# Masked graph attention layer with shared and top-2 routed expert FFN

A Trainium2 kernel in raw Bass, and a series of changes to it. Each change is traced through the code, then its result is given.

The kernel runs phase after phase, each in a block with one instruction stream per engine, ordered by semaphores. attention_phase handles 32 groups of four tiles: it normalises, attends under the adjacency mask, keeps the residual in x_res and fp16 split rows in x_rows, and fills slots_dram with blank rows carrying an out-of-range pair number. router_phase gives each of the 32768 token-expert pairs a slot; shared_phase runs the shared expert while gpsimd scatters the pair rows into slots_dram. routed_phase takes slots_dram in 72 units of 512 rows with four buffers: sync loads, PE transposes and multiplies, vector scales, and gpsimd scatters results to pairs_dram by pair number. combine_phase adds the two weighted results per token to x_res and stores the output.

## The inputs

The reference program's inputs, by name, type and shape:

~~~text
x: float32 [128, 128, 128]
adj: float32 [128, 128, 128]
L0_gnn_Wq: float32 [128, 128]
L0_gnn_bq: float32 [128]
L0_gnn_Wk: float32 [128, 128]
L0_gnn_bk: float32 [128]
L0_gnn_Wv: float32 [128, 128]
L0_gnn_bv: float32 [128]
L0_gnn_Wo: float32 [128, 128]
L0_gnn_bo: float32 [128]
L0_ffn_Wr: float32 [128, 8]
L0_ffn_W1s: float32 [128, 512]
L0_ffn_b1s: float32 [512]
L0_ffn_W2s: float32 [512, 128]
L0_ffn_b2s: float32 [128]
L0_ffn_W1p: float32 [8, 128, 512]
L0_ffn_b1p: float32 [8, 512]
L0_ffn_W2p: float32 [8, 512, 128]
L0_ffn_b2p: float32 [8, 128]
~~~

## The kernel

This version passes the check below. Parts that the changes do not touch are left out, as marked.

~~~python
from contextlib import ExitStack
import concourse.bass as bass
from concourse import mybir
ALU = mybir.AluOpType
ACT = mybir.ActivationFunctionType
AX_X = mybir.AxisListType.X
F32 = mybir.dt.float32
U32 = mybir.dt.uint32
I32 = mybir.dt.int32
F16 = mybir.dt.float16
BF16 = mybir.dt.bfloat16
P = 128
NT = 128
GT = 4
NG = NT // GT
H = 8
HD = 16
VW = HD + 1
NEG = -9000000000000000.0
EPS = 1e-5
E = 8
EA = E + 1
FC = 4
F = FC * P
TOP = 2
SHARED = E
UT = GT * P
NU = TOP * NT * P // UT + E
ROW = P + 2
XS = 64.0
WS = 64.0
HS = 16.0
def attention_phase(nc, ctx, d, x_res, x_rows, logits, xT_dram, slots_dram):
    def sb(name, shape, dt=F32):
        return ctx.enter_context(nc.sbuf_tensor(name, shape, dt))
    def ps(name, shape, dt=F32):
        return ctx.enter_context(nc.psum_tensor(name, shape, dt))
    def sem(name):
        return ctx.enter_context(nc.semaphore(name))
    ident = sb("ident", [P, P])
    ident16 = sb("ident16", [P, P], F16)
    identb = sb("identb", [P, P], BF16)
    ones = sb("ones", [P, P])
    wq, wk, wv, wo = (sb(n, [P, P]) for n in ("wq", "wk", "wv", "wo"))
    wr = sb("wr", [P, E])
    wr64 = sb("wr64", [P, E])
    wr16 = sb("wr16", [P, 2, E], F16)
    cols = sb("cols", [P, 3])
    parity = sb("parity", [P, 2])
    no_pair = sb("no_pair", [P, 1], U32)
    qb = sb("qb", [P, 1])
    kb = sb("kb", [P, 2])
    bv_mat = sb("bv_mat", [P, P])
    bo_rows = sb("bo_rows", [P, P])
    out_bias = sb("out_bias", [P, P])
    adj = sb("adj", [P, 2, GT, P])
    negmask = sb("negmask", [P, 2, GT, P], BF16)
    xn = sb("xn", [P, GT, P])
    xnT = sb("xnT", [P, GT * P])
    QT = sb("QT", [P, 2, GT * P])
    KT = sb("KT", [P, 2, 2, GT * P])
    V = sb("V", [P, 2, GT, H, VW])
    probs = sb("probs", [P, 2, H, P])
    probsT = sb("probsT", [P, H, P])
    attn = sb("attn", [P, GT, H, HD])
    attnT = sb("attnT", [P, GT * P])
    xc = sb("xc", [P, GT, P])
    xc2 = sb("xc2", [P, GT, P])
    xs2 = sb("xs2", [P, GT, P])
    x16 = sb("x16", [P, GT, 2, P], F16)
    xT = sb("xT", [P, 2, 2, GT * P], F16)
    blank = sb("blank", [P, ROW], U32)
    bn1 = sb("bn1", [P, GT, 6])
    mv1 = sb("mv1", [P, 2, GT, 2])
# ... lines 75 to 84 left out
    S = ps("S", [P, 4, 512])
    PT = ps("PT", [P, H, P])
    PV = ps("PV", [P, 512])
# ... lines 88 to 100 left out
    def wait(eng, name, count):
        if not (isinstance(count, int) and count <= 0):
            eng.wait_ge(s[name], count)
    def set_up(eng, g):
        if not isinstance(g, int):
            eng.wait_ge(prep, 4)
    def has(g, off=0, n=NG):
        return not isinstance(g, int) or 0 <= g - off < n
    M0_ORDER = [("xT", -1, "xT_sb"), ("Q", -1, "q_sb"), ("K", -1, "k_sb"), ("V", -1, "v_sb"),
                ("x2T", 2, "x2T_sb"), ("aT", 1, "aT_sb"), ("lg", 2, "lg_sb"), ("out", 1, "x2_done")]
    def m0_free(pe, task, g):
        at = [t[0] for t in M0_ORDER].index(task)
        while True:
            at -= 1
            if at < 0:
                at, g = len(M0_ORDER) - 1, g - 1
                if isinstance(g, int) and g < -1:
                    return
            _, off, emptied = M0_ORDER[at]
            if has(g, off):
                wait(pe, emptied, g - off + 1)
                return
    blank_ready = sem("blank_ready")
    slots_blank = sem("slots_blank")
    xT_stored = [sem("xT_stored0"), sem("xT_stored1")]
    NCONST = 12
    nc_block = ctx.enter_context(nc.Block())
    @nc_block.sync
    def _(sp):
        for dst, src in ((ident[:], d["ident"]), (parity[:], d["parity"]), (wq[:], d["Wq"]), (wk[:], d["Wk"]),
                         (wv[:], d["Wv"]), (wo[:], d["Wo"]), (wr[:], d["Wr"]),
                         (cols[:, 0:1], d["bq"].unsqueeze(1)), (cols[:, 1:2], d["bk"].unsqueeze(1)),
                         (cols[:, 2:3], d["bv"].unsqueeze(1)),
                         (bo_rows[:], d["bo"].unsqueeze(0).to_broadcast([P, P])),
                         (no_pair[:], d["no_pair"])):
            sp.dma_start(dst, src).then_inc(consts, 16)
        sp.wait_ge(blank_ready, 2)
        for n in range(0, NU, NU // 8):
            sp.dma_start(slots_dram[bass.ds(n * GT * P, NU // 8 * GT * P), :].rearrange("(j p) c -> p j c", p=P),
                         blank[:].unsqueeze(1).to_broadcast([P, NU // 8 * GT, ROW])).then_inc(slots_blank, 16)
        def load(g, q):
            wait(sp, "mask_ready", g - 1)
            sp.dma_start(x_res[:, bass.ds(g * GT, GT), :],
                         d["x"][bass.ds(g * GT, GT)].rearrange("b t c -> t b c")).then_inc(loaded[q], 16)
            sp.dma_start(adj[:, q], d["adj"][bass.ds(g * GT, GT)].rearrange("b t c -> t b c")).then_inc(loaded[q], 16)
        def store_xT(g, q):
            wait(sp, "x2T_sb", g + 1)
            sp.dma_start(xT_dram[bass.ds(g, 1)].rearrange("o p a t -> p o a t"),
                         xT[:, q].unsqueeze(1)).then_inc(xT_stored[q], 16)
        load(0, 0)
        load(1, 1)
        load(2, 0)
        load(3, 1)
        with sp.Fori(2, NG // 2) as r:
            load(2 * r, 0)
            load(2 * r + 1, 1)
            store_xT(2 * r - 4, 0)
            store_xT(2 * r - 3, 1)
        for g in range(NG - 4, NG):
            store_xT(g, g % 2)
        sp.wait_ge(slots_blank, 16 * 8)
        sp.wait_ge(xT_stored[0], 16 * NG // 2)
        sp.wait_ge(xT_stored[1], 16 * NG // 2)
    def pair_blocks(eng, step):
        step(-1, 1)
        step(0, 0)
        step(1, 1)
        with eng.Fori(1, NG // 2 - 1) as r:
            step(2 * r, 0)
            step(2 * r + 1, 1)
        step(NG - 2, 0)
        step(NG - 1, 1)
        step(NG, 0)
        step(NG + 1, 1)
    @nc_block.gpsimd
    def _(pool):
        pool.wait_ge(consts, 16 * NCONST)
        pool.memset(ones[:], 1.0).then_inc(prep, 1)
        pool.memset(V[:, :, :, :, HD:VW], 1.0).then_inc(prep, 1)
        pool.memset(half[:], -0.5)
        pool.memset(blank[:, 0:P], 0)
        pool.memset(blank[:, P + 1:ROW], 0).then_inc(blank_ready, 1)
        pool.tensor_copy(blank[:, P:P + 1], no_pair[:]).then_inc(blank_ready, 1)
        pool.tensor_copy(ident16[:], ident[:]).then_inc(prep, 1)
        pool.tensor_copy(identb[:], ident[:]).then_inc(prep, 1)
        def norm1(g, q):
            wait(pool, "ln1_stats", g + 1)
            wait(pool, "xT_ps", g)
            pool.tensor_tensor(rs1[:, q], ve1[:, q], half[:], ALU.pow).then_inc(s["rs1_done"], 1)
            xg = x_res[:, bass.ds(g * GT, GT), :]
            pool.wait_ge(s["rs1_done"], 1)
            pool.tensor_tensor(xc[:], xg, mv1[:, q, :, 0:1].to_broadcast([P, GT, P]),
                               ALU.subtract).then_inc(s["xc1_done"], 1)
            wait(pool, "rs1_done", g + 1)
            wait(pool, "xc1_done", g + 1)
            pool.tensor_tensor(xn[:], xc[:], rs1[:, q].unsqueeze(2).to_broadcast([P, GT, P]),
                               ALU.mult).then_inc(s["xn_ready"], 1)
            set_up(pool, g)
            wait(pool, "xn_ready", g + 1)
            if isinstance(g, int) and g == 0:
                pool.wait_ge(prep, 11)
            pool.tensor_tensor(xg, xg, out_bias[:].unsqueeze(1).to_broadcast([P, GT, P]),
                               ALU.add).then_inc(s["bias_added"], 1)
        def split(g):
            wait(pool, "ln2_stats", g + 1)
            wait(pool, "rows_kept", g)
            pool.tensor_tensor(rs2s[:], ve2[:], half[:], ALU.pow).then_inc(s["rs2_done"], 1)
            pool.tensor_tensor(xc2[:], x_res[:, bass.ds(g * GT, GT), :], mv2[:, :, 0:1].to_broadcast([P, GT, P]),
                               ALU.subtract).then_inc(s["xc2_done"], 1)
            wait(pool, "rs2_done", g + 1)
            wait(pool, "xc2_done", g + 1)
            pool.tensor_tensor(xs2[:], xc2[:], rs2s[:].unsqueeze(2).to_broadcast([P, GT, P]),
                               ALU.mult).then_inc(s["xs2_done"], 1)
            set_up(pool, g)
            wait(pool, "x2T_ps", g)
# ... lines 216 to 220 left out
            wait(pool, "split_done", g + 1)
            pool.tensor_copy(x_rows[:, bass.ds(g * GT, GT), :], x16[:].rearrange("p j a c -> p j (a c)"))\
                .then_inc(s["rows_kept"], 1)
        def step(g, q):
            if isinstance(g, int) and g == -1:
                norm1(0, 0)
            if has(g, -2):
                norm1(g + 2, q)
            if has(g, 2):
                split(g - 2)
        pair_blocks(pool, step)
    @nc_block.vector
    def _(dve):
        dve.wait_ge(consts, 16 * NCONST)
        dve.wait_ge(prep, 4)
        dve.tensor_scalar(wr64[:], wr[:], WS, None, ALU.mult).then_inc(prep, 1)
        dve.tensor_scalar(bv_mat[:], ones[:], cols[:, 2:3], None, ALU.mult).then_inc(prep, 1)
        dve.tensor_scalar(qb[:], cols[:, 0:1], 0.25, None, ALU.mult).then_inc(prep, 1)
        dve.tensor_scalar(kb[:], parity[:], cols[:, 1:2], None, ALU.mult).then_inc(prep, 1)
        dve.wait_ge(prep, 8)
        dve.tensor_copy(wr16[:, 0], wr64[:]).then_inc(prep, 1)
# ... lines 242 to 245 left out
        def stats1(g, q):
# ... lines 247 to 253 left out
            wait(dve, "bn1_done", g + 1)
            if not isinstance(g, int):
                dve.memset(turn[:], 0.0)
            for j in range(GT):
                last = dve.bn_aggr(mv1[:, q, j, :], bn1[:, j, :])
            last.then_inc(s["aggr1"], 1)
            wait(dve, "aggr1", g + 1)
            dve.tensor_scalar(ve1[:, q], mv1[:, q, :, 1], EPS, None, ALU.add).then_inc(s["ln1_stats"], 1)
        def mask(g, q):
            dve.wait_ge(loaded[q], (g // 2 + 1) * 32 if isinstance(g, int) else (g - q) * 16 + 32)
            wait(dve, "s_ps", (g - 1) * GT if isinstance(g, int) else g * GT - GT)
            dve.tensor_scalar(negmask[:, q], adj[:, q], 0.0, NEG, ALU.is_le, ALU.mult).then_inc(s["mask_ready"], 1)
        def residual_and_stats2(g):
            wait(dve, "out_ps", g + 1)
            wait(dve, "bias_added", g + 1)
            xg = x_res[:, bass.ds(g * GT, GT), :]
            dve.tensor_tensor(xg, M0[:, :].rearrange("p (j c) -> p j c", j=GT), xg, ALU.add).then_inc(s["x2_done"], 1)
            set_up(dve, g)
# ... lines 272 to 282 left out
            wait(dve, "aggr2", g + 1)
            dve.tensor_scalar(ve2[:], mv2[:, :, 1], EPS, 1.0 / (XS * XS), ALU.add, ALU.mult).then_inc(s["ln2_stats"], 1)
        def normalise(t, j):
            wait(dve, "pv_ps", t + 1)
            wait(dve, "norm_done", t)
            dve.reciprocal(rden[:], PVh[:, :, HD]).then_inc(s["rec_done"], 1)
            wait(dve, "rec_done", t + 1)
            if j == 0:
                wait(dve, "aT_ps", t // GT if isinstance(t, int) else t * 0 + t_group(t))
            dve.tensor_tensor(attn[:, j], PVh[:, :, 0:HD], rden[:].unsqueeze(2).to_broadcast([P, H, HD]),
                              ALU.mult).then_inc(s["norm_done"], 1)
        group_now = [0]
        def t_group(t):
            return group_now[0]
        def softmax_shift(t, b):
            wait(dve, "s_ps", t + 1)
            wait(dve, "sub_done", t)
            dve.tensor_reduce(smax[:].rearrange("p (r e) -> p r e", e=2), S_heads, AX_X, ALU.max).then_inc(s["max_done"], 1)
            wait(dve, "max_done", t + 1)
            wait(dve, "pt_ps", t - 1)
            dve.tensor_tensor(probs[:, b].rearrange("p (r e) k -> p r e k", e=2), S_heads,
                              smax[:].rearrange("p (r e) -> p r e", e=2).unsqueeze(3).to_broadcast([P, 4, 2, P]),
                              ALU.subtract).then_inc(s["sub_done"], 1)
        def step(g, q):
# ... lines 307 to 326 left out
    def _(act):
        act.wait_ge(prep, 8)
        def evac(task, g, q):
# ... lines 330 to 347 left out
            elif task == "x2T":
                wait(act, "x2T_ps", g + 1)
                if not isinstance(g, int) or g >= 2:
                    act.wait_ge(xT_stored[q], g * 8 if q == 0 else (g - 1) * 8)
                act.activation(xT[:, q], M16, ACT.Copy).then_inc(s["x2T_sb"], 1)
            elif task == "lg":
                set_up(act, g)
                wait(act, "lg_ps", g + 1)
                act.activation(logits[:, bass.ds(g * GT, GT), :], M0[:, 0:GT * E].rearrange("p (j e) -> p j e", e=E),
                               ACT.Copy, scale=1.0 / (XS * WS)).then_inc(s["lg_sb"], 1)
        def slot_tasks(g, q, j):
            a, b = {0: (("xT", g + 1, 1 - q), ("Q", g + 1, 1 - q)), 1: (("K", g + 1, 1 - q), ("V", g + 1, 1 - q)),
                    2: (("x2T", g - 2, q), ("aT", g - 1, 1 - q)), 3: (("lg", g - 2, q), None)}[j]
            return a, b
# ... lines 362 to 464 left out
def router_phase(nc, ctx, d, logits, mask, pair_weight, pair_slot, unit_expert):
    def sb(name, shape, dt=F32):
        return ctx.enter_context(nc.sbuf_tensor(name, shape, dt))
    def sem(name):
        return ctx.enter_context(nc.semaphore(name))
# ... lines 470 to 487 left out
    totals = ctx.enter_context(nc.psum_tensor("totals", [P, 2, E], F32))
# ... lines 489 to 491 left out
    def wide(v):
        return v.unsqueeze(2).to_broadcast([P, NT, E])
    def over_tiles(v):
        return v.unsqueeze(1).to_broadcast([P, NT, E])
    @block.sync
    def _(sp):
        sp.dma_start(rank_key[:], d["rank_key"].unsqueeze(0).to_broadcast([P, E])).then_inc(loaded, 16)
        sp.dma_start(before[:], d["before"]).then_inc(loaded, 16)
        sp.dma_start(unit_ids[:], d["unit-ids"].unsqueeze(0)).then_inc(loaded, 16)
    @block.scalar
    def _(act):
        act.wait_ge(diff_ready, 1)
        act.activation(e2[:], diff[:], ACT.Exp).then_inc(exp2_ready, 1)
    @block.tensor
    def _(pe):
        pe.wait_ge(counts_ready, 1)
        pe.matmul(totals[:, 0], before[:], run_b[:, NT - 1, :], start=True, stop=True)
        pe.matmul(totals[:, 1], all_ones[:], run_b[:, NT - 1, :], start=True, stop=True).then_inc(totals_ready, 1)
# ... lines 510 to 512 left out
        def then(ins):
            steps[0] += 1
            ins.then_inc(routed, 1)
            dve.wait_ge(routed, steps[0])
# ... lines 517 to 567 left out
class Ffn:
    def __init__(self, nc, ctx, x_rows):
        def sb(name, shape, dt=F32):
            return ctx.enter_context(nc.sbuf_tensor(name, shape, dt))
        def ps(name, shape, dt=F32):
            return ctx.enter_context(nc.psum_tensor(name, shape, dt))
# ... lines 574 to 585 left out
    def semaphores(self, nc, ctx, kind):
        def sem(name):
            return ctx.enter_context(nc.semaphore(f"{name}_{kind}"))
        self.xT_ready = [sem("xT_ready0"), sem("xT_ready1")]
        self.z_ps, self.gelu_done, self.hi_done, self.lo_done = sem("z_ps"), sem("gelu"), sem("hhi"), sem("hlo")
        self.y_ps, self.y_read, self.took_wait = sem("y_ps"), sem("y_read"), sem("took_wait")
    def take_wait(self, pool, n):
        if not (isinstance(n, int) and n == 0):
            pool.wait_ge(self.took_wait, n)
        pool.tensor_tensor(self.turn_pool[:, 0:1], self.turn_pool[:, 1:2], self.turn_pool[:, 1:2],
                           ALU.add).then_inc(self.took_wait, 1)
    def hidden(self, pe, u, e, b):
        for c in range(FC):
            if not (isinstance(u, int) and u == 0):
                pe.wait_ge(self.gelu_done, u * FC + (c + 1 - FC))
            for n, (k, m) in enumerate(((0, 0), (0, 1), (1, 0))):
                mm = pe.matmul(self.Z[:, c], self.w1[:, k, :, c * P:(c + 1) * P][:, e, :], self.xT[:, b, m],
                               start=n == 0, stop=n == 2)
            mm.then_inc(self.z_ps, 1)
    def output(self, pe, u, e, b):
        pe.wait_ge(self.lo_done, u * FC + FC)
        if not (isinstance(u, int) and u < 2):
            pe.wait_ge(self.y_read, u - 1)
        for j in range(GT):
            for c in range(FC):
                for n, (k, m) in enumerate(((0, 0), (0, 1), (1, 0))):
                    mm = pe.matmul(self.Y[:, b, j], self.h16[:, b, k, c, j * P:(j + 1) * P], self.w2[:, m, e, c],
                                   start=c == 0 and n == 0, stop=c == FC - 1 and n == 2)
        mm.then_inc(self.y_ps, 1)
    def activate(self, act, u, e, b):
        def hi(c):
            act.wait_ge(self.gelu_done, u * FC + c + 1)
            if c == 0 and not (isinstance(u, int) and u < 2):
                act.wait_ge(self.y_ps, u - 1)
            act.activation(self.h16[:, b, 0, c], self.hid[:, c], ACT.Copy, scale=HS).then_inc(self.hi_done, 1)
# ... lines 621 to 631 left out
    def lows(self, dve, u, b):
        for c in range(FC):
            dve.wait_ge(self.hi_done, u * FC + c + 1)
            dve.scalar_tensor_tensor(out=self.h16[:, b, 1, c], in0=self.hid[:, c], scalar=HS,
                                     in1=self.h16[:, b, 0, c], op0=ALU.mult, op1=ALU.subtract).then_inc(self.lo_done, 1)
def shared_phase(nc, ctx, d, f, x_res, x_rows, mask, pair_slot, xT_dram, slots_dram):
    def sb(name, shape, dt=F32):
        return ctx.enter_context(nc.sbuf_tensor(name, shape, dt))
    def sem(name):
        return ctx.enter_context(nc.semaphore(name))
    rows = sb("rows", [P, TOP * GT, ROW], U32)
    row_slot = sb("row_slot", [P, TOP * GT], U32)
    pair_ids = sb("pair_ids", [P, NT, TOP], U32)
    identc = sb("identc", [P, P])
    b1_rows = sb("b1_rows", [EA * FC, P])
    b2 = sb("b2", [EA, P])
    mask_u = sb("mask_u", [P, GT, EA])
    maskT = sb("maskT", [EA, UT])
    f.semaphores(nc, ctx, "s")
    w_loaded = [sem(f"w_loaded{i}") for i in range(FC)]
# ... lines 652 to 655 left out
    turn_set = sem("turn_set")
    row_sent = [sem(f"row_sent{i}") for i in range(TOP * GT)]
    block = ctx.enter_context(nc.Block())
    U = NG
# ... lines 660 to 663 left out
    def _(sp):
# ... lines 665 to 667 left out
        sp.dma_start(b2[0:E], d["b2p"]).then_inc(c_loaded, 16)
        sp.dma_start(b2[E:EA], d["b2s"].unsqueeze(0)).then_inc(c_loaded, 16)
        sp.dma_start(pair_ids[:], d["pair-ids"]).then_inc(c_loaded, 16)
        for n, src in enumerate(w_src):
# ... lines 672 to 676 left out
        def load(u, b):
            if not (isinstance(u, int) and u < 2):
                sp.wait_ge(f.z_ps, u * FC - FC)
            sp.dma_start(f.xT[:, b].unsqueeze(1), xT_dram[bass.ds(u, 1)].rearrange("o p a t -> p o a t"))\
                .then_inc(f.xT_ready[b], 16)
        load(0, 0)
# ... lines 683 to 687 left out
    def _(pool):
        def send(u):
            for n in range(TOP * GT):
                if n % TOP == 0:
                    pool.wait_ge(rows_ready, u * GT + n // TOP + 1)
                    f.take_wait(pool, u * GT + n // TOP)
                pool.indirect_dma_start(slots_dram, bass.IndirectOffsetOnAxis(ap=row_slot[:, n:n + 1], axis=0),
                                        rows[:, n], None).then_inc(row_sent[n], 16)
        pool.memset(f.turn_pool[:], 0.0).then_inc(turn_set, 1)
        pool.wait_ge(turn_set, 1)
        send(0)
        with pool.Fori(1, U) as u:
            send(u)
        for n in range(TOP * GT):
            pool.wait_ge(row_sent[n], 16 * U)
    @block.tensor
    def _(pe):
# ... lines 705 to 707 left out
        pe.wait_ge(w_split, len(w_src))
        def unit(u, b):
            pe.wait_ge(mask_copied, u + 1)
            if not (isinstance(u, int) and u == 0):
                pe.wait_ge(mt_sb, u)
            for j in range(GT):
                mm = pe.transpose(f.B6[0:EA, j * P:(j + 1) * P], mask_u[:, j], identc[:])
            mm.then_inc(mt_ps, 1)
            pe.wait_ge(f.xT_ready[b], u * 8 + 16 if b == 0 else u * 8 + 8)
            f.hidden(pe, u, SHARED, b)
            pe.wait_ge(mt_sb, u + 1)
            if not (isinstance(u, int) and u == 0):
                pe.wait_ge(bias_done, u)
            for j in range(GT):
                mm = pe.matmul(f.B7[:, j * P:(j + 1) * P], maskT[:, j * P:(j + 1) * P], b2[:], start=True, stop=True)
            mm.then_inc(bias_ps, 1)
            if not (isinstance(u, int) and u == 0):
                f.output(pe, u - 1, SHARED, 1 - b)
        unit(0, 0)
        unit(1, 1)
        unit(2, 0)
        unit(3, 1)
        with pe.Fori(2, U // 2) as r:
            unit(2 * r, 0)
            unit(2 * r + 1, 1)
        f.output(pe, U - 1, SHARED, 1)
    @block.scalar
    def _(act):
        act.wait_ge(b1_ps, 1)
        act.activation(f.b1[:].rearrange("p e c -> p (e c)"), f.B6[:, 0:EA * FC], ACT.Copy).then_inc(b1_sb, 1)
        def unit(u, b):
            act.wait_ge(mt_ps, u + 1)
            if not (isinstance(u, int) and u == 0):
                act.wait_ge(bias_ps, u)
            act.activation(maskT[:], f.B6[0:EA, :], ACT.Copy).then_inc(mt_sb, 1)
            f.activate(act, u, SHARED, b)
        unit(0, 0)
        unit(1, 1)
        with act.Fori(1, U // 2) as r:
            unit(2 * r, 0)
            unit(2 * r + 1, 1)
    @block.vector
    def _(dve):
        dve.wait_ge(c_loaded, 16 * 6)
        for n in range(len(w_src)):
            st = f.hid[:, n % FC]
            hi, lo = (f.w1[:, k, n] if n < EA else f.w2[:, k, n - EA].rearrange("p c d -> p (c d)") for k in range(2))
            dve.wait_ge(w_loaded[n % FC], 16 * (n // FC + 1))
            dve.tensor_scalar(hi, st, WS, None, ALU.mult).then_inc(w_hi, 1)
            dve.wait_ge(w_hi, n + 1)
            dve.scalar_tensor_tensor(out=lo, in0=st, scalar=WS, in1=hi, op0=ALU.mult,
                                     op1=ALU.subtract).then_inc(w_split, 1)
        def copy(dst, src):
            return dve.tensor_scalar(dst, src, 1.0, None, ALU.mult)
        def stage_rows(u, j):
            for k in range(TOP):
                n = j * TOP + k
                if not (isinstance(u, int) and u == 0):
                    dve.wait_ge(row_sent[n], u * 16)
                t = bass.ds(u * GT + j, 1)
                copy(rows[:, n:n + 1, 0:P].bitcast(F16), x_rows[:, t, :])
                copy(rows[:, n, P:P + 1], pair_ids[:, t, k])
                ins = copy(row_slot[:, n:n + 1], pair_slot[:, t, k])
            ins.then_inc(rows_ready, 1)
        def mask_copy(u):
            if not (isinstance(u, int) and u == 0):
                dve.wait_ge(mt_ps, u)
            copy(mask_u[:], mask[:, bass.ds(u * GT, GT), :]).then_inc(mask_copied, 1)
        def bias_add(u):
            dve.wait_ge(bias_ps, u + 1)
            xg = x_res[:, bass.ds(u * GT, GT), :]
            dve.tensor_tensor(xg, f.B7[:, :].rearrange("p (j c) -> p j c", j=GT), xg, ALU.add).then_inc(bias_done, 1)
        def add(u, b):
            dve.wait_ge(f.y_ps, u + 1)
            dve.wait_ge(bias_done, u + 1)
            xg = x_res[:, bass.ds(u * GT, GT), :].rearrange("p j c -> p (j c)")
            dve.scalar_tensor_tensor(out=xg, in0=f.Y[:, b].rearrange("p j c -> p (j c)"), scalar=1.0 / (HS * WS),
                                     in1=xg, op0=ALU.mult, op1=ALU.add).then_inc(f.y_read, 1)
        def unit(u, b):
            mask_copy(u)
            stage_rows(u, 0)
            stage_rows(u, 1)
            f.lows(dve, u, b)
            bias_add(u)
            stage_rows(u, 2)
            stage_rows(u, 3)
            if not (isinstance(u, int) and u == 0):
                add(u - 1, 1 - b)
        dve.memset(rows[:, :, P + 1:ROW], 0)
        unit(0, 0)
        unit(1, 1)
        with dve.Fori(1, U // 2) as r:
            unit(2 * r, 0)
            unit(2 * r + 1, 1)
        add(U - 1, 1)
def routed_phase(nc, ctx, d, f, x_rows, unit_expert, slots_dram, pairs_dram):
    def sem(name):
        return ctx.enter_context(nc.semaphore(name))
    f.semaphores(nc, ctx, "r")
    spare = x_rows[:, :, :].rearrange("p t c -> p (t c)")
    NIN = 4
    slot_rows = [spare[:, 2 * n * GT * ROW:2 * (n + 1) * GT * ROW].bitcast(U32).rearrange("p (j c) -> p j c", c=ROW)
                 for n in range(NIN)]
    at = 2 * NIN * GT * ROW
    y_sb = [spare[:, at + n * 2 * UT:at + (n + 1) * 2 * UT].bitcast(F32).rearrange("p (j c) -> p j c", c=P)
            for n in range(NIN)]
    at += NIN * 2 * UT
    ident16 = spare[:, at:at + P]
    loaded = [sem(f"slots_in{n}") for n in range(NIN)]
    sent = [sem(f"y_sent{n}") for n in range(NIN)]
    id_loaded, id_ready, t_ps, t_sb = sem("id_loaded"), sem("id_ready"), sem("t_ps"), sem("t_sb")
    block = ctx.enter_context(nc.Block())
    U = NU
    T16 = f.B6[:, :].bitcast(F16).rearrange("p (a t) -> p a t", a=2)
    def quads(eng, unit):
        for u in range(NIN):
            unit(u, u)
        with eng.Fori(1, U // NIN - 1) as r:
            for n in range(NIN):
                unit(NIN * r + n, n)
        for n in range(NIN):
            unit(U - NIN + n, n)
    def turns(u, n):
        return (u - n) * (16 // NIN)
    def early(u, n=0):
        return isinstance(u, int) and u < n
    @block.sync
    def _(sp):
        sp.dma_start(f.hid[:, 0, 0:P], d["ident"]).then_inc(id_loaded, 16)
        def load(u, n):
            if not early(u, NIN):
                sp.wait_ge(sent[n], turns(u, n) * GT)
            sp.dma_start(slot_rows[n], slots_dram[bass.ds(u * UT, UT), :].rearrange("(j p) c -> p j c", p=P))\
                .then_inc(loaded[n], 16)
        quads(sp, load)
    @block.gpsimd
    def _(pool):
        def send(u, n):
            pool.wait_ge(f.y_read, u + 1)
            f.take_wait(pool, u)
            for j in range(GT):
                pool.indirect_dma_start(
                    pairs_dram,
                    bass.IndirectOffsetOnAxis(ap=slot_rows[n][:, j, P:P + 1], axis=0),
                    y_sb[n][:, j], None,
                    bounds_check=TOP * NT * P - 1, oob_is_err=False).then_inc(sent[n], 16)
        quads(pool, send)
        for n in range(NIN):
            pool.wait_ge(sent[n], 16 * GT * U // NIN)
    @block.tensor
    def _(pe):
        pe.wait_ge(id_ready, 1)
        experts = {}
        def turn(u, n):
            pe.wait_ge(loaded[n], turns(u, n) + 16)
            if not early(u, 1):
                pe.wait_ge(t_sb, u)
            for part in range(2):
                for j in range(GT):
                    mm = pe.transpose(T16[:, part, j * P:(j + 1) * P], slot_rows[n][:, j, part * P // 2:(part + 1) * P // 2].bitcast(F16),
                                      ident16)
            mm.then_inc(t_ps, 1)
        def expert(u):
            return pe.value_load(unit_expert[0:1, bass.ds(u, 1)], min_val=0, max_val=E - 1)
        turn(0, 0)
        def unit(u, n):
            if not (isinstance(u, int) and u == U - 1):
                turn(u + 1, (n + 1) % NIN)
            pe.wait_ge(t_sb, u + 1)
            f.hidden(pe, u, expert(u), n % 2)
            if not early(u, 1):
                f.output(pe, u - 1, expert(u - 1), 1 - n % 2)
        quads(pe, unit)
        f.output(pe, U - 1, expert(U - 1), 1)
    @block.scalar
    def _(act):
        def unit(u, n):
            e = act.value_load(unit_expert[0:1, bass.ds(u, 1)], min_val=0, max_val=E - 1)
            f.activate(act, u, e, n % 2)
        quads(act, unit)
    @block.vector
    def _(dve):
        dve.wait_ge(id_loaded, 16)
        dve.tensor_copy(ident16, f.hid[:, 0, 0:P]).then_inc(id_ready, 1)
        dve.wait_ge(id_ready, 1)
        def keep_xT(u, n):
            dve.wait_ge(t_ps, u + 1)
            if not early(u, 2):
                dve.wait_ge(f.z_ps, u * FC - FC)
            dve.tensor_copy(f.xT[:, n % 2], T16).then_inc(t_sb, 1)
        def keep_y(u, n):
            dve.wait_ge(f.y_ps, u + 1)
            if not early(u, NIN):
                dve.wait_ge(sent[n], turns(u, n) * GT)
            dve.tensor_scalar(y_sb[n], f.Y[:, n % 2], 1.0 / (HS * WS), None, ALU.mult).then_inc(f.y_read, 1)
        keep_xT(0, 0)
        def unit(u, n):
            if not (isinstance(u, int) and u == U - 1):
                keep_xT(u + 1, (n + 1) % NIN)
            f.lows(dve, u, n % 2)
            if not early(u, 1):
                keep_y(u - 1, (n - 1) % NIN)
        quads(dve, unit)
        keep_y(U - 1, NIN - 1)
def combine_phase(nc, ctx, x_res, pair_weight, pairs_dram, out):
    def sem(name):
        return ctx.enter_context(nc.semaphore(name))
    CT = 8
    NB = 3
    y = ctx.enter_context(nc.sbuf_tensor("y_pairs", [P, NB, TOP, CT, P], F32))
    loaded = [sem(f"pairs_in{n}") for n in range(NB)]
    first_added, both_added, stored = sem("first_added"), sem("both_added"), sem("stored")
    block = ctx.enter_context(nc.Block())
    steps = NT // CT
    pairs = pairs_dram[0:TOP * NT * P, :].rearrange("(k t p) c -> p k t c", k=TOP, p=P)
    @block.sync
    def _(sp):
        for i in range(steps):
            if i >= NB:
                sp.wait_ge(both_added, i - NB + 1)
            for k in range(TOP):
                sp.dma_start(y[:, i % NB, k], pairs[:, k, i * CT:(i + 1) * CT, :]).then_inc(loaded[i % NB], 16)
    @block.scalar
    def _(act):
        for i in range(steps):
            act.wait_ge(both_added, i + 1)
            act.dma_start(out[i * CT:(i + 1) * CT].rearrange("b t c -> t b c"),
                          x_res[:, i * CT:(i + 1) * CT, :]).then_inc(stored, 16)
        act.wait_ge(stored, 16 * steps)
    @block.vector
    def _(dve):
        for i in range(steps):
            dve.wait_ge(loaded[i % NB], 16 * TOP * (i // NB + 1))
            for k in range(TOP):
                if k:
                    dve.wait_ge(first_added, i + 1)
                for t in range(CT):
                    xt = x_res[:, i * CT + t, :]
                    ins = dve.scalar_tensor_tensor(out=xt, in0=y[:, i % NB, k, t],
                                                   scalar=pair_weight[:, i * CT + t, k:k + 1], in1=xt,
                                                   op0=ALU.mult, op1=ALU.add)
                ins.then_inc(both_added if k else first_added, 1)
def build(nc, d, out):
    xT_dram = nc.dram_tensor("xT_dram", (NG, P, 2, UT), F16).ap()
    slots_dram = nc.dram_tensor("slots_dram", (NU * UT, ROW), U32).ap()
    pairs_dram = nc.dram_tensor("pairs_dram", (TOP * NT * P, P), F32).ap()
    with ExitStack() as whole:
        def sb(name, shape, dt=F32, ctx=whole):
            return ctx.enter_context(nc.sbuf_tensor(name, shape, dt))
        x_res = sb("x_res", [P, NT, P])
        pair_weight = sb("pair_weight", [P, NT, TOP])
        with ExitStack() as mid:
            mask = sb("mask", [P, NT, EA], ctx=mid)
            pair_slot = sb("pair_slot", [P, NT, TOP], U32, ctx=mid)
            unit_expert = sb("unit_expert", [1, NU], I32, ctx=mid)
            x_rows = sb("x_rows", [P, NT, 2 * P], F16, ctx=mid)
            with ExitStack() as route:
                logits = sb("logits", [P, NT, E], ctx=route)
                with ExitStack() as ctx:
                    attention_phase(nc, ctx, d, x_res, x_rows, logits, xT_dram, slots_dram)
                with ExitStack() as ctx:
                    router_phase(nc, ctx, d, logits, mask, pair_weight, pair_slot, unit_expert)
            f = Ffn(nc, mid, x_rows)
            with ExitStack() as ctx:
                shared_phase(nc, ctx, d, f, x_res, x_rows, mask, pair_slot, xT_dram, slots_dram)
            with ExitStack() as ctx:
                routed_phase(nc, ctx, d, f, x_rows, unit_expert, slots_dram, pairs_dram)
        with ExitStack() as ctx:
            combine_phase(nc, ctx, x_res, pair_weight, pairs_dram, out)
_INS = ["x", "adj"] + ["L0_gnn_" + n for n in ("Wq", "bq", "Wk", "bk", "Wv", "bv", "Wo", "bo")] + \
       ["L0_ffn_" + n for n in ("Wr", "W1s", "b1s", "W2s", "b2s", "W1p", "b1p", "W2p", "b2p")]
def kernel(**inputs):
    import numpy as _np
    import concourse.bacc as _bacc
    from concourse import mybir as _mybir
    from concourse.bass_utils import run_bass_kernel_spmd as _run
    nc = _bacc.Bacc("TRN2", target_bir_lowering=False, num_devices=1)
    arrays = {n: _np.ascontiguousarray(inputs[n]) for n in _INS}
    arrays["ident"] = _np.eye(P, dtype=_np.float32)
    even = (_np.arange(P) % 32 < HD).astype(_np.float32)
    arrays["parity"] = _np.stack([even, 1 - even], 1)
    arrays["before"] = _np.triu(_np.ones((P, P), _np.float32), 1)
    arrays["unit-ids"] = _np.arange(NU, dtype=_np.float32)
    pair = (_np.arange(NT)[None, :, None] * P + _np.arange(P)[:, None, None]
            + _np.arange(TOP)[None, None, :] * NT * P)
    arrays["pair-ids"] = pair.astype(_np.uint32)
    arrays["no_pair"] = _np.full((P, 1), TOP * NT * P, _np.uint32)
    arrays["rank_key"] = (E - _np.arange(E)).astype(_np.float32)
    fed, d = {}, {}
    for name, a in arrays.items():
        fed[f"in_{name}_dram"] = a
        d[name.split("_")[-1] if name in _INS else name] = nc.dram_tensor(
            f"in_{name}_dram", a.shape, _mybir.dt.from_np(a.dtype), kind="ExternalInput").ap()
    out = nc.dram_tensor("out_0_dram", (NT, P, P), _mybir.dt.float32, kind="ExternalOutput").ap()
    build(nc, d, out)
    r = _run(nc, [fed], core_ids=[0])
    return r.results[0]["out_0_dram"]
~~~

## The check

Each version is built for the chip and then run in the instruction-level simulator with its race detector on. The run must end, and the outputs must be finite and agree with the reference within bounds. A version can fail by a data race (a PSUM bank conflict among them), a semaphore race, a deadlock, NaN or inf, wrong values, a read of memory that it has not written, or a refusal by the build. The simulator fills memory that was never written with NaN and refuses most reads of bytes that still belong to an earlier tile.

## Change 1, to the kernel above

~~~diff
--- before.py
+++ after.py
@@ -47,7 +47,7 @@
     wr16 = sb("wr16", [P, 2, E], F16)
     cols = sb("cols", [P, 3])
     parity = sb("parity", [P, 2])
-    no_pair = sb("no_pair", [P, 1], U32)
+    spare_rows = sb("spare_rows", [P, 1], U32)
     qb = sb("qb", [P, 1])
     kb = sb("kb", [P, 2])
     bv_mat = sb("bv_mat", [P, P])
@@ -132,7 +132,7 @@
                          (cols[:, 0:1], d["bq"].unsqueeze(1)), (cols[:, 1:2], d["bk"].unsqueeze(1)),
                          (cols[:, 2:3], d["bv"].unsqueeze(1)),
                          (bo_rows[:], d["bo"].unsqueeze(0).to_broadcast([P, P])),
-                         (no_pair[:], d["no_pair"])):
+                         (spare_rows[:], d["spare_rows"])):
             sp.dma_start(dst, src).then_inc(consts, 16)
         sp.wait_ge(blank_ready, 2)
         for n in range(0, NU, NU // 8):
@@ -180,7 +180,7 @@
         pool.memset(half[:], -0.5)
         pool.memset(blank[:, 0:P], 0)
         pool.memset(blank[:, P + 1:ROW], 0).then_inc(blank_ready, 1)
-        pool.tensor_copy(blank[:, P:P + 1], no_pair[:]).then_inc(blank_ready, 1)
+        pool.tensor_copy(blank[:, P:P + 1], spare_rows[:]).then_inc(blank_ready, 1)
         pool.tensor_copy(ident16[:], ident[:]).then_inc(prep, 1)
         pool.tensor_copy(identb[:], ident[:]).then_inc(prep, 1)
         def norm1(g, q):
@@ -849,8 +849,7 @@
                 pool.indirect_dma_start(
                     pairs_dram,
                     bass.IndirectOffsetOnAxis(ap=slot_rows[n][:, j, P:P + 1], axis=0),
-                    y_sb[n][:, j], None,
-                    bounds_check=TOP * NT * P - 1, oob_is_err=False).then_inc(sent[n], 16)
+                    y_sb[n][:, j], None).then_inc(sent[n], 16)
         quads(pool, send)
         for n in range(NIN):
             pool.wait_ge(sent[n], 16 * GT * U // NIN)
@@ -950,7 +949,7 @@
 def build(nc, d, out):
     xT_dram = nc.dram_tensor("xT_dram", (NG, P, 2, UT), F16).ap()
     slots_dram = nc.dram_tensor("slots_dram", (NU * UT, ROW), U32).ap()
-    pairs_dram = nc.dram_tensor("pairs_dram", (TOP * NT * P, P), F32).ap()
+    pairs_dram = nc.dram_tensor("pairs_dram", (TOP * NT * P + P, P), F32).ap()
     with ExitStack() as whole:
         def sb(name, shape, dt=F32, ctx=whole):
             return ctx.enter_context(nc.sbuf_tensor(name, shape, dt))
@@ -991,7 +990,7 @@
     pair = (_np.arange(NT)[None, :, None] * P + _np.arange(P)[:, None, None]
             + _np.arange(TOP)[None, None, :] * NT * P)
     arrays["pair-ids"] = pair.astype(_np.uint32)
-    arrays["no_pair"] = _np.full((P, 1), TOP * NT * P, _np.uint32)
+    arrays["spare_rows"] = (TOP * NT * P + _np.arange(P)).astype(_np.uint32)[:, None]
     arrays["rank_key"] = (E - _np.arange(E)).astype(_np.float32)
     fed, d = {}, {}
     for name, a in arrays.items():
~~~

The change fills blank slots with per-partition row numbers from spare_rows, lengthens pairs_dram by P rows, and drops the bounds check from the routed scatter. Two things are to be checked: whether every index that send reads from slot_rows names a row inside pairs_dram, and whether writes by different scatters to the same row of pairs_dram are ordered.

`spare_rows` holds 32768 + p on partition p, and `pairs_dram` now has 32768 + 128 = 32896 rows. Pair numbers end at 16384 + 127 * 128 + 127 = 32767. Every index that `send` reads therefore names a row inside `pairs_dram`, and without the bounds check every one is written.

`blank` is broadcast over all columns, so blank rows of partition p carry the same number in every j. The 72 units hold 36864 rows for 32768 pairs, which leaves 4096 blank rows for 128 spare rows. Each unit serves one expert and `NU` adds `E` units for rounding up; the part-filled units can hold at most 8 * 511 = 4088 blanks, so a whole unit is blank too. Any unit with more than 128 blanks repeats a partition in two of its four scatters.

Those four scatters are issued with no wait between them; `y_read` and `take_wait` act once per unit. The Trainium skill's page "DMA: Bandwidth & Descriptors" says one engine's queue does not order two DMAs' writes. Two writes to one row of `pairs_dram` race. `combine_phase` never reads the spare rows, so a chip's output would not suffer.

Verdict: it fails with a data race.

Result: the version failed with a data race.

~~~text
RaceCondition: Single-core race (core 0)
WRITE(pairs_dram) without proper synchronization with prior op WRITE(pairs_dram) that updates y_sent2 to 160, but this WRITE only waited on y_sent2 >= 128. Both are SDMA packets (numbered per (queue, engine) ring, over the whole run, in the order their producers registered them): prior is packet #297 on SWDGE queue 0 (qPoolDynamic) engine 2; current is packet #298 on SWDGE queue 0 (qPoolDynamic) engine 2: same ring (engine 2), but no packet from #297 up to (not including) #298 carries DMB or WB, and a bit on the later packet itself orders nothing before it. Remedy: DMB or WB on the earlier pac [cut]
[cut]
~~~

## Change 2, to the kernel above

This one passes the check and is taken as given; a later change starts from it.

~~~diff
--- before.py
+++ after.py
@@ -147,18 +147,26 @@
             wait(sp, "x2T_sb", g + 1)
             sp.dma_start(xT_dram[bass.ds(g, 1)].rearrange("o p a t -> p o a t"),
                          xT[:, q].unsqueeze(1)).then_inc(xT_stored[q], 16)
+        def blank_slots(unit, n):
+            sp.dma_start(slots_dram[bass.ds(unit * UT, n * UT), :].rearrange("(j p) c -> p j c", p=P),
+                         blank[:].unsqueeze(1).to_broadcast([P, n * GT, ROW])).then_inc(slots_blank, 16)
         load(0, 0)
         load(1, 1)
         load(2, 0)
         load(3, 1)
+        loops = NG // 2 - 2
+        per_loop = NU // loops
+        sp.wait_ge(blank_ready, 2)
+        blank_slots(loops * per_loop, NU - loops * per_loop)
         with sp.Fori(2, NG // 2) as r:
             load(2 * r, 0)
             load(2 * r + 1, 1)
             store_xT(2 * r - 4, 0)
             store_xT(2 * r - 3, 1)
+            blank_slots((r - 2) * per_loop, per_loop)
         for g in range(NG - 4, NG):
             store_xT(g, g % 2)
-        sp.wait_ge(slots_blank, 16 * 8)
+        sp.wait_ge(slots_blank, 16 * (loops + 1))
         sp.wait_ge(xT_stored[0], 16 * NG // 2)
         sp.wait_ge(xT_stored[1], 16 * NG // 2)
     def pair_blocks(eng, step):
@@ -813,6 +821,9 @@
             for n in range(NIN)]
     at += NIN * 2 * UT
     ident16 = spare[:, at:at + P]
+    at += P
+    pair_of = [spare[:, at + n * 2 * GT:at + (n + 1) * 2 * GT].bitcast(U32) for n in range(NIN)]
+    numbers_kept = sem("numbers_kept")
     loaded = [sem(f"slots_in{n}") for n in range(NIN)]
     sent = [sem(f"y_sent{n}") for n in range(NIN)]
     id_loaded, id_ready, t_ps, t_sb = sem("id_loaded"), sem("id_ready"), sem("t_ps"), sem("t_sb")
@@ -836,7 +847,7 @@
         sp.dma_start(f.hid[:, 0, 0:P], d["ident"]).then_inc(id_loaded, 16)
         def load(u, n):
             if not early(u, NIN):
-                sp.wait_ge(sent[n], turns(u, n) * GT)
+                sp.wait_ge(numbers_kept, u + 1 - NIN)
             sp.dma_start(slot_rows[n], slots_dram[bass.ds(u * UT, UT), :].rearrange("(j p) c -> p j c", p=P))\
                 .then_inc(loaded[n], 16)
         quads(sp, load)
@@ -848,7 +859,7 @@
             for j in range(GT):
                 pool.indirect_dma_start(
                     pairs_dram,
-                    bass.IndirectOffsetOnAxis(ap=slot_rows[n][:, j, P:P + 1], axis=0),
+                    bass.IndirectOffsetOnAxis(ap=pair_of[n][:, j:j + 1], axis=0),
                     y_sb[n][:, j], None,
                     bounds_check=TOP * NT * P - 1, oob_is_err=False).then_inc(sent[n], 16)
         quads(pool, send)
@@ -900,11 +911,17 @@
             if not early(u, NIN):
                 dve.wait_ge(sent[n], turns(u, n) * GT)
             dve.tensor_scalar(y_sb[n], f.Y[:, n % 2], 1.0 / (HS * WS), None, ALU.mult).then_inc(f.y_read, 1)
+        def keep_numbers(u, n):
+            dve.wait_ge(t_sb, u + 1)
+            if not early(u, NIN):
+                dve.wait_ge(sent[n], turns(u, n) * GT)
+            dve.tensor_scalar(pair_of[n], slot_rows[n][:, :, P], 1.0, None, ALU.mult).then_inc(numbers_kept, 1)
         keep_xT(0, 0)
         def unit(u, n):
             if not (isinstance(u, int) and u == U - 1):
                 keep_xT(u + 1, (n + 1) % NIN)
             f.lows(dve, u, n % 2)
+            keep_numbers(u, n)
             if not early(u, 1):
                 keep_y(u - 1, (n - 1) % NIN)
         quads(dve, unit)
~~~

## Change 3, on top of change 2

~~~diff
--- before.py
+++ after.py
@@ -134,10 +134,6 @@
                          (bo_rows[:], d["bo"].unsqueeze(0).to_broadcast([P, P])),
                          (no_pair[:], d["no_pair"])):
             sp.dma_start(dst, src).then_inc(consts, 16)
-        sp.wait_ge(blank_ready, 2)
-        for n in range(0, NU, NU // 8):
-            sp.dma_start(slots_dram[bass.ds(n * GT * P, NU // 8 * GT * P), :].rearrange("(j p) c -> p j c", p=P),
-                         blank[:].unsqueeze(1).to_broadcast([P, NU // 8 * GT, ROW])).then_inc(slots_blank, 16)
         def load(g, q):
             wait(sp, "mask_ready", g - 1)
             sp.dma_start(x_res[:, bass.ds(g * GT, GT), :],
~~~

The change removes the eight up-front blanking DMAs, leaving slots_dram to be blanked by the blank_slots calls before and inside the sync loop. Two things are to be checked: whether those calls cover each row of slots_dram exactly once and match the slots_blank wait, and whether numbers_kept lets load overwrite slot_rows[n] only after all its readers have finished.

`loops` is 32 / 2 - 2 = 14 and `per_loop` is 72 // 14 = 5. The call before the loop blanks units 70 and 71. The loop runs r from 2 to 15 and blanks units 5(r - 2) to 5(r - 2) + 4, together 0 to 69. All 72 units are written once, by 15 DMAs on disjoint rows after `blank_ready` reaches 2. They add 15 * 16 = 240, which is what `16 * (loops + 1)` waits for, so the count is full only when every one has landed.

`slot_rows[n]` has two readers, the transposes and `keep_numbers`. `keep_numbers(u, n)` waits for `t_sb` at u + 1; `keep_xT(u, n)` gave that after `t_ps`, raised by the last transpose of the unit, and PE completes matmuls in order. `load` of unit u + 4 waits for `numbers_kept` at u + 1, the completion of that copy.

The scatter reads `pair_of[n]` instead. `keep_numbers` reuses it after `sent[n]` reaches 16(u - n), all earlier scatters of the buffer. `send` waits for `keep_y(u)`, which the in-order vector queue runs after `keep_numbers(u)` with other vector operations between.

Verdict: it passes the check.

Result: the version passed the check.

## Change 4, on top of change 3

~~~diff
--- before.py
+++ after.py
@@ -843,7 +843,7 @@
         sp.dma_start(f.hid[:, 0, 0:P], d["ident"]).then_inc(id_loaded, 16)
         def load(u, n):
             if not early(u, NIN):
-                sp.wait_ge(numbers_kept, u + 1 - NIN)
+                sp.wait_ge(sent[n], turns(u, n) * GT)
             sp.dma_start(slot_rows[n], slots_dram[bass.ds(u * UT, UT), :].rearrange("(j p) c -> p j c", p=P))\
                 .then_inc(loaded[n], 16)
         quads(sp, load)
~~~

The change makes the routed load wait on sent[n] in place of numbers_kept before refilling slot_rows[n], while the scatter still takes its indices from pair_of. Two things are to be checked: whether the awaited count of sent[n] implies that keep_numbers and the transposes have finished reading slot_rows[n], and whether pair_of[n] is complete before send reads it.

`sent[n]` at `turns(u, n) * GT` is 16(u - n): 64 per earlier use of the buffer, four scatters of 16. Unit u's own scatters need this load first, so nothing else can fill the count, and reaching it means the scatters of unit u - 4 are complete. Those were issued after `y_read` reached u - 3, raised by `keep_y(u - 4)`. On the vector queue that comes after `keep_numbers(u - 4)`, with other operations between, so this read of `slot_rows[n]` is over. `keep_numbers` itself had waited for `t_sb`, behind `t_ps`, so the transposes were done too. The load depends on loads no later than unit u - 2, through `keep_xT(u - 2)` ahead of `keep_y(u - 4)`, so no circle forms.

`pair_of[n]` is written by `keep_numbers(u, n)` inside `unit(u, n)`. `send` waits for `keep_y(u, n)`, which runs one vector `unit` later, or after the loop for the last. The Trainium skill's page "PSUM — Partial Sum Buffer" states that VectorE's queue is strict FIFO and that attached increments fire on completion. The indices are in place, and `numbers_kept` simply has no waiter.

Verdict: it passes the check.

Result: the version passed the check.
